# A change to a kernel

A Trainium2 kernel in Tile for eight cores. Each change is traced through the code before it is run; then its result is given, and at the end why.

## The reference

~~~python
import numpy as np
import jax
import jax.numpy as jnp
def _softmax(x, axis=-1):
    return jax.nn.softmax(x, axis=axis)
def _gelu(x):
    return jax.nn.gelu(x, approximate=True)
def _silu(x):
    return jax.nn.silu(x)
def _sigmoid(x):
    return jax.nn.sigmoid(x)
def _layernorm(x, axis=-1, eps=1e-05):
    m = jnp.mean(x, axis=axis, keepdims=True)
    v = jnp.var(x, axis=axis, keepdims=True)
    return (x - m) / jnp.sqrt(v + eps)
def _scatter_add(tgt, idx, src, axis=0):
    return tgt.at[idx].add(src)
def _segment_sum(src, seg, n):
    return jax.ops.segment_sum(src, seg, n)
kernel_name = 'mk_adaln_d1_jaxref_r8_9ac680'
def setup_float32(seed: int=0):
    np.random.seed(seed)
    _w = jnp.asarray
    def _L0_attn_setup():
        import jax, jax.numpy as jnp
        import numpy as np
        B, S, D = (1, 512, 128)
        H, W = (16, 64)
        HD = D // H
        key = jax.random.key(0)
        k1, k2, k3 = jax.random.split(key, 3)
        x = jax.random.normal(k1, (B, S, D), dtype=jnp.float32)
        w_qkv = jax.random.normal(k2, (D, 3 * D), dtype=jnp.float32) * 0.02
        w_out = jax.random.normal(k3, (D, D), dtype=jnp.float32) * 0.02
        return {'x': x, 'w_qkv': w_qkv, 'w_out': w_out}
    _L0_attn_in = _L0_attn_setup()
    def _L0_ffn_setup():
        import jax, jax.numpy as jnp
        import numpy as np
        DIM = 128
        HID = 352
        E = 8
        TOPK = 2
        B, S = (4, 128)
        key = jax.random.key(0)
        k_x, k_g, k1, k2, k3 = jax.random.split(key, 5)
        scale_d = 1.0 / np.sqrt(DIM)
        scale_h = 1.0 / np.sqrt(HID)
        return {'x': jax.random.normal(k_x, (B, S, DIM), dtype=jnp.float32), 'Wg': jax.random.normal(k_g, (E, DIM), dtype=jnp.float32) * scale_d, 'W1': jax.random.normal(k1, (E, HID, DIM), dtype=jnp.float32) * scale_d, 'W3': jax.random.normal(k3, (E, HID, DIM), dtype=jnp.float32) * scale_d, 'W2': jax.random.normal(k2, (E, DIM, HID), dtype=jnp.float32) * scale_h}
    _L0_ffn_in = _L0_ffn_setup()
    _L0_c = _w((lambda *s: np.random.randn(*s).astype(np.float32) * 0.05)(8, 128))
    _L0_wmod = _w((lambda *s: np.random.randn(*s).astype(np.float32) * 0.05)(128, 6 * 128) * 128 ** (-0.5))
    _d = {'L0_attn_x': _L0_attn_in['x'], 'L0_attn_w_qkv': _L0_attn_in['w_qkv'], 'L0_attn_w_out': _L0_attn_in['w_out'], 'L0_ffn_Wg': _L0_ffn_in['Wg'], 'L0_ffn_W1': _L0_ffn_in['W1'], 'L0_ffn_W3': _L0_ffn_in['W3'], 'L0_ffn_W2': _L0_ffn_in['W2'], 'L0_c': _L0_c, 'L0_wmod': _L0_wmod}
    _x0 = _d['L0_attn_x']
    _d['L0_attn_x'] = jax.random.normal(jax.random.fold_in(jax.random.key(0), 1), (8, 256, 128), dtype=_x0.dtype)
    del _x0
    return _d
def reference_float32(L0_attn_x, L0_attn_w_qkv, L0_attn_w_out, L0_ffn_Wg, L0_ffn_W1, L0_ffn_W3, L0_ffn_W2, L0_c, L0_wmod):
    def _L0_attn_ref(x, w_qkv, w_out):
        import jax, jax.numpy as jnp
        import numpy as np
        B, S, D = (1, 512, 128)
        H, W = (16, 64)
        HD = D // H
        b, s, d = x.shape
        qkv = x @ w_qkv
        q, k, v = jnp.split(qkv, 3, axis=-1)
        to_heads = lambda t: t.reshape(b, s, H, HD).transpose(0, 2, 1, 3)
        q, k, v = map(to_heads, (q, k, v))
        C = s // W
        qc = q.reshape(b, H, C, W, HD)
        kc = k.reshape(b, H, C, W, HD)
        vc = v.reshape(b, H, C, W, HD)
        zero = jnp.zeros_like(kc[:, :, :1])
        k_prev = jnp.concatenate([zero, kc[:, :, :-1]], axis=2)
        v_prev = jnp.concatenate([jnp.zeros_like(vc[:, :, :1]), vc[:, :, :-1]], axis=2)
        kcat = jnp.concatenate([k_prev, kc], axis=3)
        vcat = jnp.concatenate([v_prev, vc], axis=3)
        scores = jnp.einsum('bhcqd,bhckd->bhcqk', qc, kcat) / HD ** 0.5
        wq = jnp.arange(W)
        jk = jnp.arange(2 * W)
        ci = jnp.arange(C)
        causal = wq[:, None] + W >= jk[None, :]
        valid = ci[:, None, None] * W + jk[None, None, :] - W >= 0
        mask = causal[None] & valid
        scores = jnp.where(mask[None, None], scores, -jnp.inf)
        attn = jax.nn.softmax(scores, axis=-1)
        out = jnp.einsum('bhcqk,bhckd->bhcqd', attn, vcat)
        out = out.reshape(b, H, s, HD).transpose(0, 2, 1, 3).reshape(b, s, d)
        return out @ w_out
    def _L0_ffn_ref(x, Wg, W1, W3, W2):
        import jax, jax.numpy as jnp
        import numpy as np
        DIM = 128
        HID = 352
        E = 8
        TOPK = 2
        B, S = (4, 128)
        Bsz, Ssz, D = x.shape
        xt = x.reshape(Bsz * Ssz, D)
        scores = xt @ Wg.T
        top_vals, top_idx = jax.lax.top_k(scores, TOPK)
        weights = jax.nn.softmax(top_vals, axis=-1)
        h1 = jnp.einsum('td,ehd->teh', xt, W1)
        h3 = jnp.einsum('td,ehd->teh', xt, W3)
        expert_out = jnp.einsum('teh,edh->ted', jax.nn.silu(h1) * h3, W2)
        idx = top_idx[:, :, None]
        sel = jnp.take_along_axis(expert_out, idx, axis=1)
        out = jnp.sum(sel * weights[:, :, None], axis=1)
        return out.reshape(Bsz, Ssz, D)
    x = L0_attn_x
    mod = (_silu(L0_c) @ L0_wmod).reshape(L0_c.shape[0], 6, 1, -1)
    sa, ca, ga, sb, cb, gb = (mod[:, 0], mod[:, 1], mod[:, 2], mod[:, 3], mod[:, 4], mod[:, 5])
    ga = (2 * (ga >= 0) - 1) * jnp.maximum(jnp.abs(ga), 0.25)
    gb = (2 * (gb >= 0) - 1) * jnp.maximum(jnp.abs(gb), 0.25)
    h = _layernorm(x, axis=-1) * (1 + ca) + sa
    x = x + ga * _L0_attn_ref(h, L0_attn_w_qkv, L0_attn_w_out)
    h = _layernorm(x, axis=-1) * (1 + cb) + sb
    x = x + gb * _L0_ffn_ref(h, L0_ffn_Wg, L0_ffn_W1, L0_ffn_W3, L0_ffn_W2)
    return x
_drawn_inputs = setup_float32
def setup_float32(seed=0):
    import zlib
    import numpy as np
    out = dict(_drawn_inputs(seed))
    spreads = {}
    factors = {'L0_attn_w_qkv': 8.0, 'L0_attn_w_out': 8.0}
    for name, (base, spread) in spreads.items():
        noise = np.random.default_rng([zlib.crc32(name.encode()), seed]).standard_normal(out[name].shape)
        drawn = base * np.exp(spread * noise) if base else spread * noise
        out[name] = jnp.asarray(drawn.astype(out[name].dtype))
    for name, factor in factors.items():
        out[name] = (out[name] * factor).astype(out[name].dtype)
    return out
def setup_inputs():
    return {k: jnp.asarray(v).astype(jnp.bfloat16) for k, v in setup_float32(0).items()}
def reference(**inputs):
    out = reference_float32(**{k: v.astype(jnp.float32) for k, v in inputs.items()})
    return jax.tree.map(lambda v: v.astype(jnp.bfloat16), out)
~~~

## The kernel

This version passes the check below.

~~~python
import concourse.bass as bass
import concourse.tile as tile
from concourse import mybir
BF = mybir.dt.bfloat16
F32 = mybir.dt.float32
ALU = mybir.AluOpType
AF = mybir.ActivationFunctionType
ET = mybir.EngineType
SH = ("core_a", "core_b", "hbm")
NEG = -1e30
CH = (1, 2, 0)
ORDER = """
ex0a gps:H wt20:G vps:F q1 sg wl2 ab m1b:A ex0b sc1b ad0:C wgT bc2 wl0 bc0 m1a:D sc1a vmA an0:F gab rec0
woutg att0 xid1:C xid0:G ex1b fill1:H op0 ex1a bn0 ag0 ad1:D ln0 rs0 rec1 an1:E xn0 c2 att1 fill6:H
xp0:D gb ws10 h20 fill1:H op1 ws20 bn1 c1P fm1:E rp0:D mx0 h1_01:F h1_03:A ag1 add1 table th0 ge0 pow1
ab_0 si_01 fe h1_00:B h1_05:H si_00 si_03 fm2:E wr0 wp00:D fi xn1 h1_04:F xp1:B wp01:E ws01 xw00 h21
ws00 h1_02:A si_05 h3_01:D xw01 rp1:B si_04 si_02 mx1 gt_01 th1 ge1 IF h3_02:H h3_00:E h3_04:F h3_05:A
h1_06:D ab_1 wr1 gt_05 y_01 cq_02 h1_09:H cp_00 cp_04 wp10:B si_06 h1_08:E si_09 dm_02 xw10 y_05 si_08
wp11:F xw11 ws11 h3_03:A h1_07:D ws21 si_07 h3_07:B pm_04 h1_11:H y_02 si_11 gt_03 pm_00 h3_06:E y_04
y_03 y_00 ob0 gt_07 h3_09:B h3_11:H h3_08:A cp_09 h1_10:G gt_06 gt_11 h3_10:E si_10 y_07 gt_08 y_11
pm_09 y_06 y_08 y_09 gt_10 y_10 ob1D
""".split()
def input_shard_spec():
    return {
        "L0_attn_x": (SH, None, None),
        "L0_c": (SH, None),
        "L0_ffn_W1": (SH, None, None),
        "L0_ffn_W3": (SH, None, None),
        "L0_ffn_W2": (SH, None, None),
    }
def kernel(tc, ins, outs):
    with tc.sbuf_pool(name="sb", bufs=1) as sb, \
         tc.tile_pool(name="ps", bufs=1, space=bass.MemoryType.PSUM) as pp:
        with tc.manual_schedule(engines={ET.PE, ET.Activation, ET.DVE, ET.Pool}):
            emit(tc, sb, pp, ins, outs[0])
def emit(tc, sb, pp, ins, out_d):
    nc = tc.nc
    V, S, G, T = nc.vector, nc.scalar, nc.gpsimd, nc.tensor
    x_d, c_d, wmod_d = ins["L0_attn_x"], ins["L0_c"], ins["L0_wmod"]
    wqkv_d, wout_d, wg_d = ins["L0_attn_w_qkv"], ins["L0_attn_w_out"], ins["L0_ffn_Wg"]
    w1_d, w3_d, w2_d = ins["L0_ffn_W1"], ins["L0_ffn_W3"], ins["L0_ffn_W2"]
    GRP = [list(range(8))]
    held = [None]
    def bank(tag, name, dt=F32):
        if tag == "keep":
            return held[0]
        k = "ABCDEFGH".index(tag)
        b = big[:, 512 * k:512 * k + 512]
        return b if dt == F32 else b.bitcast(dt)
    def st(shape, dt, name):
        return sb.tile(shape, dt, name=name)
    big = pp.tile([128, 4096], F32, name="big")
    def flat(a):
        return a.rearrange("p a b -> p (a b)")
    S.preload_act_table_set("natural_log_exp_and_others")
    x = st([128, 2, 128], BF, "x")
    nc.sync.dma_start(out=x[:], in_=x_d[0].rearrange("(t p) d -> p t d", p=128))
    ccol = st([128, 1], BF, "ccol")
    nc.scalar.dma_start(out=ccol[:], in_=c_d[:, :].rearrange("o p -> p o"))
    wmod = st([128, 768], BF, "wmod")
    nc.sync.dma_start(out=wmod[:], in_=wmod_d[:, :])
    wqkv = st([128, 384], BF, "wqkv")
    nc.scalar.dma_start(out=wqkv[:], in_=wqkv_d[:, :])
    zb = st([128, 256], BF, "zb")
    V.memset(zb[:], 0.0)
    ident = st([128, 128], BF, "ident")
    V.memset(ident[:], 0.0)
    G.affine_select(out=ident[:], in_=ident[:], compare_op=ALU.not_equal, fill=1.0, base=0,
                    pattern=[[-1, 128]], channel_multiplier=1)
    mk = st([128, 2, 64], BF, "mk")
    V.memset(mk[:], 0.0)
    G.affine_select(out=mk[64:128], in_=mk[64:128], compare_op=ALU.is_ge, fill=NEG, base=0,
                    pattern=[[0, 2], [1, 64]], channel_multiplier=-1)
    mk0 = st([128, 2, 64], BF, "mk0")
    G.tensor_copy(out=mk0[:], in_=mk[:])
    G.memset(mk0[0:64, 0, :], NEG)
    w1r = st([128, 3, 128], BF, "w1r")
    w3r = st([128, 3, 128], BF, "w3r")
    w2r = st([128, 384], BF, "w2r")
    for wr_, wd in ((w1r, w1_d), (w3r, w3_d)):
        V.memset(wr_[96:128], 0.0)
        nc.sync.dma_start(out=wr_[0:117], in_=wd[0, 0:351].rearrange("(p c) d -> p c d", c=3))
    V.memset(w2r[:, 352:384], 0.0)
    nc.sync.dma_start(out=w2r[:, 0:352], in_=w2_d[0])
    for wr_, wd in ((w1r, w1_d), (w3r, w3_d)):
        nc.sync.dma_start(out=wr_[117:118, 0, :], in_=wd[0, 351:352])
    wout = st([128, 128], BF, "wout")
    nc.sync.dma_start(out=wout[:], in_=wout_d[:, :])
    wgr = st([8, 128], BF, "wgr")
    nc.sync.dma_start(out=wgr[:], in_=wg_d[:, :])
    eps = st([128, 1], F32, "eps")
    V.memset(eps[:], 1e-5)
    wqv = st([128, 4, 4, 32], BF, "wqv")
    V.memset(wqv[:], 0.0)
    hT = st([128, 320], BF, "hT")
    V.memset(hT[:, 0:64], 0.0)
    kT = st([128, 320], BF, "kT")
    V.memset(kT[:, 0:64], 0.0)
    om = st([128, 4, 32], BF, "om")
    V.memset(om[:], 0.0)
    for j in range(4):
        V.memset(om[:, j, 8 * j:8 * j + 8], 1.0)
    mhalf = st([128, 1], F32, "mhalf")
    V.memset(mhalf[:], -0.5)
    vm = st([128, 4, 4, 4, 32], BF, "vm")
    G.memset(vm[:, 0:2], 0.0)
    G.memset(vm[:, 2:4], 0.0)
    def fill(n, tag, w=256):
        junk = bank(tag, "junk")
        for _ in range(n):
            T.matmul(junk[:, 0:w], lhsT=zb[:, 0:128], rhs=zb[:, 0:w], start=True, stop=True)
    pt = st([128, 2, 4, 2, 4, 64], BF, "pt")
    B = {}
    def mask(p, g, tag=None, dst=None):
        m = mk0 if p == 0 else mk
        if dst is None:
            dst = B["sp", p, g] = bank(tag, "sp%d" % g)
        T.matmul(dst[:].rearrange("p (c j w) -> p c j w", c=2, j=4), lhsT=ident[:],
                 rhs=m[:].unsqueeze(2).to_broadcast([128, 2, 4, 64]), start=True, stop=False,
                 skip_group_check=True)
    fill(48, "C", 20)
    mask(0, 0, "A")
    mask(0, 1, "B")
    mask(0, 2, "C")
    mask(0, 3, "D")
    fill(2, "E", 64)
    st1 = st([128, 2, 6], F32, "st1")
    mv1 = st([128, 2, 2], F32, "mv1")
    xn1 = st([128, 2, 128], BF, "xn1")
    ec = st([128, 1], F32, "ec")
    e1 = st([128, 1], F32, "e1")
    er = st([128, 1], F32, "er")
    sc1 = st([128, 1], BF, "sc1")
    sc = st([128, 128], BF, "sc")
    l1 = st([128, 2], F32, "l1")
    r1 = st([128, 2], F32, "r1")
    S.activation(ec[:], ccol[:], AF.Exp, scale=-1.0)
    for t in range(2):
        V.bn_stats(out=st1[:, t, :], in_=x[:, t, :])
        if t == 1:
            V.reciprocal(out=er[:], in_=e1[:])
        V.bn_aggr(out=mv1[:, t, :], in_=st1[:, t, :])
        if t == 0:
            V.tensor_scalar(out=e1[:], in0=ec[:], scalar1=1.0, scalar2=None, op0=ALU.add)
        S.activation(l1[:, t:t + 1], mv1[:, t, 1:2], AF.Ln, bias=eps[:])
        S.activation(r1[:, t:t + 1], l1[:, t:t + 1], AF.Exp, scale=-0.5)
    mps = bank("F", "mps")
    mcol = st([128, 4], F32, "mcol")
    for t in range(2):
        if t == 0:
            V.tensor_tensor(out=sc1[:], in0=ccol[:], in1=er[:], op=ALU.mult)
        V.tensor_scalar(out=xn1[:, t, :], in0=x[:, t, :], scalar1=mv1[:, t, 0:1], scalar2=r1[:, t:t + 1],
                        op0=ALU.subtract, op1=ALU.mult)
    for k, j in enumerate((0, 3, 1, 4)):
        T.matmul(mps[:, k:k + 1], lhsT=wmod[:, 128 * j:128 * j + 128], rhs=sc1[:], start=True, stop=True)
    S.copy(mcol[:, 0:2], mps[:, 0:2])
    S.activation(mcol[:, 2:4], mps[:, 2:4], AF.Identity, bias=1.0)
    xt = [bank("G", "xt0", BF), bank("H", "xt1", BF)]
    for t in range(2):
        T.transpose(xt[t][:, 0:128], xn1[:, t, :], ident[:])
        fill(2, "E", 64)
    for t in range(2):
        V.tensor_scalar(out=hT[:, 64 + 128 * t:192 + 128 * t], in0=xt[t][:, 0:128], scalar1=mcol[:, 2:3],
                        scalar2=mcol[:, 0:1], op0=ALU.mult, op1=ALU.add)
    for j in range(4):
        G.tensor_copy(out=wqv[:, j, :, 8 * j:8 * j + 8],
                      in_=wqkv[:, 0:128].rearrange("p (g k) -> p g k", k=32)[:, :, 8 * j:8 * j + 8])
    G.tensor_tensor(out=sc[:], in0=ccol[:, 0:1].to_broadcast([128, 128]), in1=er[:, 0:1].to_broadcast([128, 128]),
                    op=ALU.mult)
    qv = [st([128, 4, 128], BF, "qv%d" % t) for t in range(2)]
    wloc = st([128, 3, 384], BF, "wloc")
    wall = st([128, 3, 8, 384], BF, "wall")
    wcast = tc.collective(replica_groups=GRP, shared_outs=[wall[:]], sems=3)
    cc = wcast.__enter__()
    def bcast(i):
        cc.remote_dma_broadcast_einops(wall[:, i], wloc[:, i], remote_sem=cc.sems[i], repeat="R p f -> S p R f")
        cc.wait_inc(cc.sems[i], 16, acquire=[wall[:, i]])
        if i == CH[-1]:
            wcast.__exit__(None, None, None)
    w2v = w2r[:].rearrange("p (k c) -> p c k", c=3)
    def wt(i, o):
        T.transpose(o[:, 0:128], w1r[:, i, :], ident[:])
        T.transpose(o[:, 128:256], w3r[:, i, :], ident[:])
        T.transpose(o[:, 256:384], w2v[:, i, :], ident[:])
    def kproj(t, kps):
        T.matmul(kps[:, 0:128], lhsT=wqkv[:, 128:256], rhs=hT[:, 64 + 128 * t:192 + 128 * t],
                 start=True, stop=True)
    def qproj(t, j, o):
        T.matmul(o, lhsT=wqv[:, j].rearrange("p g k -> p (g k)"), rhs=hT[:, 64 + 128 * t:192 + 128 * t],
                 start=True, stop=True)
    q0b = bank("G", "q0b")
    q0a = bank("F", "q0a")
    kps = bank("E", "kps")
    for j in range(2):
        qproj(0, j, q0a[:, 128 * j:128 * j + 128])
    kproj(0, kps[:, 0:128])
    for j in range(2):
        qproj(0, 2 + j, q0b[:, 128 * j:128 * j + 128])
    wtA = bank("H", "wtA", BF)
    wt(1, wtA[:, 0:384])
    V.tensor_copy(out=qv[0][:, 0:2, :], in_=q0a[:, 0:256].rearrange("p (j w) -> p j w", j=2))
    S.copy(kT[:, 64:192], kps[:, 0:128])
    kproj(1, kps[:, 128:256])
    S.copy(qv[0][:, 2:4, :], q0b[:, 0:256].rearrange("p (j w) -> p j w", j=2))
    V.tensor_copy(out=wloc[:, 1, :], in_=wtA[:, 0:384])
    S.copy(kT[:, 192:320], kps[:, 128:256])
    bcast(1)
    qv4 = [a[:].rearrange("p j (c w) -> p j c w", w=64) for a in qv]
    atT = st([128, 2, 128], BF, "atT")
    rec = st([128, 2, 128], F32, "rec")
    lnd = st([128, 2, 128], F32, "lnd")
    def scores(p, gs):
        for ci in range(2):
            c = 2 * p + ci
            for g in gs:
                r = slice(32 * g, 32 * g + 32)
                T.matmul(B["sp", p, g][:, 256 * ci:256 * ci + 256].rearrange("p (j w) -> p j w", j=4),
                         lhsT=kT[r, 64 * c:64 * c + 128], rhs=qv4[p][r, :, ci, :], start=False, stop=True,
                         skip_group_check=True)
    def exps(p, g, n, b):
        S.activation(pt[:, p, g:g + n].rearrange("p g c j w -> p (g c j w)"), b, AF.Exp, scale=8.0 ** -0.5)
    def exp_pair(p, g, n):
        k = TAG[p, g]
        exps(p, g, n, big[:, 512 * k:512 * (k + n)])
    def den(p, tag):
        d = B["dn", p] = bank(tag, "den")
        for j in range(4):
            for g in range(4):
                T.matmul(d[32 * g:32 * g + 32, 0:128].rearrange("p (c w) -> p c w", c=2), lhsT=om[:, j, :],
                         rhs=pt[:, p, g, :, j, :], start=(j == 0), stop=(j == 3), skip_group_check=True,
                         tile_position=(0, 32 * g))
    def num(p, tag):
        n = B["nm", p] = bank(tag, "num")
        for ci in range(2):
            for j in range(4):
                for g in range(4):
                    T.matmul(n[32 * g:32 * g + 32, 64 * ci:64 * ci + 64], lhsT=vm[:, 2 * p + ci, j, g, :],
                             rhs=pt[:, p, g, ci, j, :], start=(j == 0), stop=(j == 3), skip_group_check=True,
                             tile_position=(0, 32 * g))
    TAG = {(0, 0): 0, (0, 2): 2}
    def mask_pair(g, tag):
        k = "ABCDEFGH".index(tag)
        TAG[1, g] = k
        mask(1, g, tag)
        mask(1, g + 1, "ABCDEFGH"[k + 1])
    def vproj(tag):
        vps = B["vps"] = bank(tag, "vps")
        for c in range(4):
            T.matmul(vps[:, 128 * c:128 * c + 128], lhsT=hT[:, 64 * c:64 * c + 128], rhs=wqkv[:, 256:384],
                     start=True, stop=True)
    def vmask(copy):
        vsrc = B["vps"][:].rearrange("p (c g k) -> p c g k", g=4, k=32)
        for j in range(4):
            copy(out=vm[:, :, j, :, 8 * j:8 * j + 8], in_=vsrc[:, :, :, 8 * j:8 * j + 8])
    def gproj(tag):
        gps = B["gps"] = bank(tag, "gps")
        T.matmul(gps[:, 0:128], lhsT=sc[:], rhs=wmod[:, 256:384], start=True, stop=True)
        T.matmul(gps[:, 128:256], lhsT=sc[:], rhs=wmod[:, 640:768], start=True, stop=True)
    def wtrans(tag):
        w = B["wt"] = bank(tag, "wt0", BF)
        wt(2, w[:, 0:384])
        wt(0, w[:, 384:768])
        T.transpose(w[:, 768:776], wgr[:], ident[0:8, 0:8])
    sg = st([128, 256], F32, "sg")
    ab = st([128, 256], F32, "ab")
    gab = st([128, 256], F32, "gab")
    gb = st([128, 128], BF, "gb")
    woutg = st([128, 128], BF, "woutg")
    wgT = st([128, 8], BF, "wgT")
    xn2 = st([128, 2, 128], BF, "xn2")
    h2T = st([128, 2, 128], BF, "h2T")
    xw = st([128, 2, 8, 128], BF, "xw")
    wps = st([128, 2, 2, 512], BF, "wps")
    sm = [st([128, 64], F32, "sm%d" % t) for t in range(2)]
    wr = st([128, 2, 8], BF, "wr")
    s1 = st([128, 12, 512], BF, "s1")
    gt = st([128, 12, 512], BF, "gt")
    h3s = st([128, 12, 512], BF, "h3s")
    w2g = st([128, 3, 8, 128], BF, "w2g")
    ob = st([128, 2, 128], BF, "ob")
    allo = [st([128, 8, 128], BF, "allo%d" % t) for t in range(2)]
    cf = st([128, 2, 2, 128], BF, "cf")
    one = st([128, 1], BF, "one")
    V.memset(one[:], 1.0)
    ff = st([128, 1], BF, "ff")
    fi = st([1, 1], mybir.dt.int32, "fi")
    def xid(t, tag):
        B["y", t] = bank(tag, "y") if tag else B["y", t]
        T.matmul(Y(t), lhsT=ident[:], rhs=x[:, t, :], start=True, stop=False, skip_group_check=True)
    def xid2(tag):
        b = bank(tag, "y")
        B["y", 0], B["y", 1] = b[:, 0:128], b[:, 128:256]
        T.matmul(b[:, 0:256], lhsT=ident[:], rhs=flat(x[:]), start=True, stop=False, skip_group_check=True)
    def Y(t):
        return B["y", t][:, 0:128]
    scores(0, range(4))
    qps1 = bank("E", "qps1")
    for j in range(4):
        qproj(1, j, qps1[:, 128 * j:128 * j + 128])
    OP = {}
    RD = {}
    def add(name, fn, *rd):
        OP[name] = fn
        RD[name] = rd
    add("ex0", lambda tag: exp_pair(0, 0, 4))
    for p in range(2):
        add("ex%da" % p, lambda tag, p=p: exp_pair(p, 0, 2))
        add("ex%db" % p, lambda tag, p=p: exp_pair(p, 2, 2))
    add("m1a", lambda tag: mask_pair(0, tag))
    add("m1b", lambda tag: mask_pair(2, tag))
    add("sc1a", lambda tag: scores(1, (0, 1)))
    add("sc1b", lambda tag: scores(1, (2, 3)))
    add("vps", vproj)
    add("gps", gproj)
    add("wt20", wtrans)
    add("q1", lambda tag: V.tensor_copy(out=qv[1][:], in_=qps1[:].rearrange("p (j w) -> p j w", j=4)))
    add("vm", lambda tag: vmask(V.tensor_copy), "vps")
    add("vmA", lambda tag: vmask(lambda out, in_: S.copy(out, in_)), "vps")
    add("sg", lambda tag: V.tensor_scalar(out=sg[:], in0=B["gps"][:, 0:256], scalar1=0.0, scalar2=0.5, op0=ALU.is_ge,
                                          op1=ALU.subtract), "gps")
    add("ab", lambda tag: V.tensor_tensor(out=ab[:], in0=B["gps"][:, 0:256], in1=sg[:], op=ALU.mult), "gps")
    add("gab", lambda tag: V.scalar_tensor_tensor(out=gab[:], in0=ab[:], scalar=0.125, in1=sg[:], op0=ALU.max,
                                                  op1=ALU.mult))
    add("woutg", lambda tag: V.scalar_tensor_tensor(out=woutg[:], in0=wout[:], scalar=4.0, in1=gab[:, 0:128],
                                                    op0=ALU.mult, op1=ALU.mult))
    add("gb", lambda tag: G.tensor_scalar(out=gb[:], in0=gab[:, 128:256], scalar1=4.0, scalar2=None, op0=ALU.mult))
    for c, o in ((2, 0), (0, 384)):
        add("wl%d" % c, lambda tag, c=c, o=o: V.tensor_copy(out=wloc[:, c, :], in_=B["wt"][:, o:o + 384]), "wt")
        add("wl%dA" % c, lambda tag, c=c, o=o: S.copy(wloc[:, c, :], B["wt"][:, o:o + 384]), "wt")
        add("bc%d" % c, lambda tag, c=c: bcast(c))
    add("wgT", lambda tag: V.tensor_scalar(out=wgT[:], in0=B["wt"][:, 768:776], scalar1=0.5, scalar2=None,
                                           op0=ALU.mult), "wt")
    add("xid", xid2)
    for t in range(2):
        add("xid%d" % t, lambda tag, t=t: xid(t, tag))
    add("table", lambda tag: S.preload_act_table_set("silu_and_others"))
    def h2_act(t):
        S.activation(h2T[:, t, :], B["xp", t][:, 0:128], AF.Identity, scale=mcol[:, 3:4], bias=mcol[:, 1:2])
    def xpose(t, tag):
        xp = B["xp", t] = bank(tag, "xp", BF)
        T.transpose(xp[:, 0:128], xn2[:, t, :], ident[:])
    def rproj(t, tag):
        rp = B["rp", t] = bank(tag, "rp")
        T.matmul(rp[:, 0:8], lhsT=h2T[:, t, :], rhs=wgT[:], start=True, stop=True)
    def wbc(t, i, tag):
        wp = bank(tag, "wp")
        B["wp", t, i] = wp
        for k in range(4):
            T.matmul(wp[:, 128 * k:128 * k + 128], lhsT=wr[:, t, 4 * i + k:4 * i + k + 1].to_broadcast([128, 128]),
                     rhs=ident[:], start=True, stop=True)
    def weigh(t, i, src):
        V.tensor_tensor(out=xw[:, t, 4 * i:4 * i + 4, :], in0=src.rearrange("p (e t) -> p e t", e=4),
                        in1=h2T[:, t, :].unsqueeze(1).to_broadcast([128, 4, 128]), op=ALU.mult)
    for t in range(2):
        def tile_ops(t, s, T_):
            add("ad" + T_, lambda tag: den(t, tag))
            add("an" + T_, lambda tag: num(t, tag))
            add("rec" + T_, lambda tag: V.reciprocal(out=rec[:, t, :], in_=B["dn", t][:, 0:128]), ("dn", t))
            add("lnd" + T_, lambda tag: S.activation(lnd[:, t, :], B["dn", t][:, 0:128], AF.Ln), ("dn", t))
            add("rece" + T_, lambda tag: S.activation(rec[:, t, :], lnd[:, t, :], AF.Exp, scale=-1.0))
            add("att" + T_, lambda tag: V.tensor_tensor(out=atT[:, t, :], in0=B["nm", t][:, 0:128], in1=rec[:, t, :],
                                                        op=ALU.mult), ("nm", t))
            add("op" + T_, lambda tag: T.matmul(Y(t), lhsT=atT[:, t, :], rhs=woutg[:], start=False, stop=True,
                                                skip_group_check=True))
            add("bn" + T_, lambda tag: V.bn_stats(out=s[:, 0:6], in_=Y(t)))
            add("ag" + T_, lambda tag: V.bn_aggr(out=s[:, 8:10], in_=s[:, 0:6]))
            add("ln" + T_, lambda tag: S.activation(s[:, 10:11], s[:, 9:10], AF.Ln, bias=eps[:]))
            add("rs" + T_, lambda tag: S.activation(s[:, 11:12], s[:, 10:11], AF.Exp, scale=-0.5))
            add("add" + T_, lambda tag: G.tensor_tensor(out=s[:, 10:11], in0=s[:, 9:10], in1=eps[:], op=ALU.add))
            add("pow" + T_, lambda tag: G.tensor_tensor(out=s[:, 11:12], in0=s[:, 10:11], in1=mhalf[:], op=ALU.pow))
            add("xn" + T_, lambda tag: V.tensor_scalar(out=xn2[:, t, :], in0=Y(t), scalar1=s[:, 8:9],
                                                       scalar2=s[:, 11:12], op0=ALU.subtract, op1=ALU.mult))
            add("xp" + T_, lambda tag: xpose(t, tag))
            add("h2" + T_, lambda tag: V.tensor_scalar(out=h2T[:, t, :], in0=B["xp", t][:, 0:128],
                                                       scalar1=mcol[:, 3:4], scalar2=mcol[:, 1:2], op0=ALU.mult,
                                                       op1=ALU.add), ("xp", t))
            add("h2" + T_ + "A", lambda tag: h2_act(t), ("xp", t))
            add("rp" + T_, lambda tag: rproj(t, tag))
            add("mx" + T_, lambda tag: V.max(out=s[:, 16:24], in_=B["rp", t][:, 0:8]), ("rp", t))
            add("th" + T_, lambda tag: S.activation(s[:, 24:25], s[:, 17:18], AF.Tanh, scale=-1.0, bias=s[:, 16:17]))
            add("ge" + T_, lambda tag: V.tensor_scalar(out=s[:, 40:48], in0=B["rp", t][:, 0:8], scalar1=s[:, 17:18],
                                                       scalar2=0.5, op0=ALU.is_ge, op1=ALU.mult), ("rp", t))
            add("ab_" + T_, lambda tag: V.scalar_tensor_tensor(out=s[:, 32:40], in0=B["rp", t][:, 0:8],
                                                               scalar=s[:, 16:17], in1=s[:, 40:48], op0=ALU.is_ge,
                                                               op1=ALU.subtract), ("rp", t))
            add("wr" + T_, lambda tag: V.scalar_tensor_tensor(out=wr[:, t, :], in0=s[:, 32:40], scalar=s[:, 24:25],
                                                              in1=s[:, 40:48], op0=ALU.mult, op1=ALU.add))
            for i in range(2):
                n = T_ + str(i)
                b = ("wp", t, i)
                add("wp" + n, lambda tag, i=i: wbc(t, i, tag))
                add("xw" + n, lambda tag, i=i, b=b: weigh(t, i, B[b][:]), b)
                add("xc" + n, lambda tag, i=i, b=b: S.copy(wps[:, t, i], B[b][:]), b)
                add("xm" + n, lambda tag, i=i: weigh(t, i, wps[:, t, i]))
            add("ob" + T_, lambda tag: (S.copy(ob[:, t, :], Y(t)), store(t)))
            add("ob" + T_ + "D", lambda tag: (V.tensor_copy(out=ob[:, t, :], in_=Y(t)), store(t)))
        tile_ops(t, sm[t], str(t))
    def store(t):
        with tc.collective(replica_groups=GRP, shared_outs=[allo[t][:]], sems=1) as cc:
            cc.remote_dma_broadcast_einops(flat(allo[t][:]), ob[:, t, :], remote_sem=cc.sems[0],
                                           repeat="R (a b) f -> S (R a) (b f)", sizes={"a": 16, "b": 8})
            cc.wait_inc(cc.sems[0], 16, acquire=[allo[t][:]])
        nc.sync.dma_start(out=out_d[:, 128 * t:128 * t + 128, :].rearrange("r (a b) d -> r a (b d)", a=16),
                          in_=flat(allo[t][:]))
    def scale_w2(i, hf):
        G.tensor_tensor(out=w2g[:, i, 4 * hf:4 * hf + 4], in0=wall[:, i, 4 * hf:4 * hf + 4, 256:384],
                        in1=gb[:].unsqueeze(1).to_broadcast([128, 4, 128]), op=ALU.mult)
    def h1_mm(k, t, hf, i, tag):
        h = bank(tag, "h1") if tag else B["h1", k]
        B["h1", k] = h
        for e in range(4):
            T.matmul(h[:, 128 * e:128 * e + 128], lhsT=wall[:, i, 4 * hf + e, 0:128], rhs=h2T[:, t, :],
                     start=True, stop=True)
    def h3_mm(k, t, hf, i, tag):
        h = bank(tag, "h3") if tag else B["h3", k]
        B["h3", k] = h
        for e in range(4):
            T.matmul(h[:, 128 * e:128 * e + 128], lhsT=wall[:, i, 4 * hf + e, 128:256], rhs=xw[:, t, 4 * hf + e, :],
                     start=True, stop=True)
    def y_mm(k, t, hf, i):
        for e in range(4):
            T.matmul(Y(t), lhsT=gt[:, k, 128 * e:128 * e + 128], rhs=w2g[:, i, 4 * hf + e, :], start=False, stop=True,
                     skip_group_check=True)
    for hf in range(2):
        for i in CH:
            add("ws%d%d" % (i, hf), lambda tag, i=i, hf=hf: scale_w2(i, hf))
    for k in range(12):
        def unit(k, t, hf, i):
            K = "_%02d" % k
            add("h1" + K, lambda tag: h1_mm(k, t, hf, i, tag))
            add("si" + K, lambda tag: S.activation(s1[:, k], B["h1", k][:], AF.Silu), ("h1", k))
            add("h3" + K, lambda tag: h3_mm(k, t, hf, i, tag))
            add("gt" + K, lambda tag: V.tensor_tensor(out=gt[:, k], in0=B["h3", k][:], in1=s1[:, k], op=ALU.mult),
                ("h3", k))
            for n in ("cp", "cq"):
                add(n + K, lambda tag: S.copy(h3s[:, k], B["h3", k][:]), ("h3", k))
            add("pm" + K, lambda tag: G.tensor_tensor(out=gt[:, k], in0=h3s[:, k], in1=s1[:, k], op=ALU.mult))
            add("dm" + K, lambda tag: V.tensor_tensor(out=gt[:, k], in0=h3s[:, k], in1=s1[:, k], op=ALU.mult))
            add("y" + K, lambda tag: y_mm(k, t, hf, i))
        unit(k, k // 6, k % 6 // 3, CH[k % 3])
    add("c1", lambda tag: V.tensor_scalar(out=cf[:, 0], in0=rec[:], scalar1=2.0 ** -60, scalar2=None, op0=ALU.is_ge))
    add("c2", lambda tag: V.tensor_scalar(out=cf[:, 1], in0=rec[:], scalar1=2.0 ** 60, scalar2=None, op0=ALU.is_le))
    add("c1P", lambda tag: G.tensor_scalar(out=cf[:, 0], in0=rec[:], scalar1=2.0 ** -60, scalar2=None, op0=ALU.is_ge))
    add("c2P", lambda tag: G.tensor_scalar(out=cf[:, 1], in0=rec[:], scalar1=2.0 ** 60, scalar2=None, op0=ALU.is_le))
    def count1(tag):
        b = B["fc"] = bank(tag, "fc")
        for k in range(4):
            T.matmul(b[:, 0:1], lhsT=cf[:, k // 2, k % 2, :], rhs=one[:], start=(k == 0), stop=(k == 3))
    def count2(tag):
        b = B["fd"] = bank(tag, "fd")
        T.matmul(b[0:1, 0:1], lhsT=ff[:], rhs=one[:], start=True, stop=True)
    add("fm1", count1)
    add("fe", lambda tag: V.tensor_scalar(out=ff[:], in0=B["fc"][:, 0:1], scalar1=512.0, scalar2=None,
                                          op0=ALU.is_equal), "fc")
    add("fm2", count2)
    add("fi", lambda tag: V.tensor_copy(out=fi[:], in_=B["fd"][0:1, 0:1]), "fd")
    am = st([128, 192], BF, "am")
    mq = st([128, 2, 192], F32, "mq")
    sq = st([128, 2, 2, 192], F32, "sq")
    mx = st([128, 2, 16], F32, "mx")
    nmd = st([128, 2, 512], BF, "nmd")
    om4 = st([128, 4, 4, 32], BF, "om4")
    ones = st([128, 128], BF, "ones")
    def safe_setup(tag):
        V.memset(am[:], 0.0)
        V.tensor_copy(out=am[:, 0:64], in_=mk[:, 0, :])
        V.memset(am[0:64, 64:128], NEG)
        V.memset(am[64:128, 128:192], NEG)
        b = bank(tag, "qk")
        T.matmul(b[:, 0:128], lhsT=am[:, 0:128], rhs=ident[:], start=True, stop=True)
        T.matmul(b[0:64, 128:192], lhsT=am[64:128, 128:192], rhs=ident[64:128, 64:128], start=True, stop=True)
        T.matmul(b[64:128, 128:192], lhsT=mk[64:128, 1, :], rhs=ident[64:128, 64:128], start=True, stop=True)
        for p in range(2):
            V.tensor_copy(out=mq[:, p, :], in_=b[:, 0:192])
        V.memset(mq[:, 0, 0:64], NEG)
        V.memset(ones[:], 1.0)
        V.tensor_copy(out=om4[:], in_=om[:].unsqueeze(2).to_broadcast([128, 4, 4, 32]))
    def safe_softmax(p, tags):
        for k in range(8):
            q = bank(tags[k % 2], "qm")
            for i in range(2):
                g, j = k // 2, 2 * (k % 2) + i
                r = slice(32 * g, 32 * g + 32)
                T.matmul(q[:, 192 * i:192 * i + 192], lhsT=qv[p][r, j, :], rhs=kT[r, 128 * p:128 * p + 192],
                         start=True, stop=True)
            V.tensor_tensor(out=sq[:, k % 2], in0=q[:, 0:384].rearrange("p (i k) -> p i k", i=2),
                            in1=mq[:, p:p + 1, :].to_broadcast([128, 2, 192]), op=ALU.add)
            V.tensor_reduce(out=mx[:, 0, 2 * k:2 * k + 2], in_=sq[:, k % 2], axis=mybir.AxisListType.X, op=ALU.max)
        V.tensor_scalar(out=mx[:, 1, :], in0=mx[:, 0, :], scalar1=-1.0, scalar2=None, op0=ALU.mult)
        for g in range(4):
            nd = nmd[:, g % 2].rearrange("p (c j w) -> p c j w", c=2, j=4)
            V.tensor_tensor(out=nd, in0=ident[:].rearrange("p (c w) -> p c w", c=2).unsqueeze(2)
                            .to_broadcast([128, 2, 4, 64]),
                            in1=mx[:, 1, 4 * g:4 * g + 4].unsqueeze(1).unsqueeze(3).to_broadcast([128, 2, 4, 64]),
                            op=ALU.mult)
            mask(p, g, tags[g % 2])
            scores(p, (g,))
            T.matmul(B["sp", p, g][:], lhsT=ones[:], rhs=nmd[:, g % 2], start=False, stop=True, skip_group_check=True)
            exps(p, g, 1, B["sp", p, g][:])
        dn, nm = bank(tags[0], "den"), bank(tags[1], "num")
        for j in range(4):
            T.matmul(dn[:].rearrange("p (g c w) -> p g c w", g=4, c=2), lhsT=om4[:, j].rearrange("p g k -> p (g k)"),
                     rhs=pt[:, p, :, :, j, :], start=(j == 0), stop=(j == 3), skip_group_check=True)
        for ci in range(2):
            for j in range(4):
                T.matmul(nm[:, 256 * ci:256 * ci + 256].rearrange("p (g w) -> p g w", g=4),
                         lhsT=vm[:, 2 * p + ci, j].rearrange("p g k -> p (g k)"), rhs=pt[:, p, :, ci, j, :],
                         start=(j == 0), stop=(j == 3), skip_group_check=True)
        for g in range(4):
            r = slice(32 * g, 32 * g + 32)
            V.reciprocal(out=rec[r, p, :], in_=dn[r, 128 * g:128 * g + 128])
            V.tensor_tensor(out=atT[r, p, :].rearrange("p (c w) -> p c w", c=2),
                            in0=nm[r, :].rearrange("p (c g w) -> p c g w", c=2, g=4)[:, :, g, :],
                            in1=rec[r, p, :].rearrange("p (c w) -> p c w", c=2), op=ALU.mult)
    BANKOP = {"xp0": ("xp", 0), "xp1": ("xp", 1), "rp0": ("rp", 0), "rp1": ("rp", 1)}
    for k in range(12):
        BANKOP["h1_%02d" % k] = ("h1", k)
        BANKOP["h3_%02d" % k] = ("h3", k)
    for k in range(4):
        BANKOP["wp%d%d" % (k // 2, k % 2)] = ("wp", k // 2, k % 2)
    def guard(done, todo, owner):
        flag = nc.values_load(fi[0:1, 0:1], engines=[ET.PE, ET.Activation, ET.DVE],
                              skip_runtime_bounds_check_because="only compared")
        late = {b for n in todo for b in RD.get(n, ())} | {"y0", "y1", "yb"}
        live = {tag for tag, b in owner.items() if b in late}
        free = [tag for tag in "ABCDEFGH" if tag not in live]
        first = ["op0", "op1", "bn0", "bn1", "ag0", "ag1", "ln0", "rs0", "ln1", "rs1", "table"]
        again = [n for n in done if n[:2] in ("xn", "xp", "h2", "rp", "mx", "th", "ge", "wr", "wp", "xw", "xc", "xm",
                                              "h1", "si", "h3", "gt", "cp", "cq", "pm", "dm", "y_") or n[:3] == "ab_"]
        assert "xn0" in done and "xn1" in done and "table" in done
        with tc.If(flag != 129):
            S.preload_act_table_set("natural_log_exp_and_others")
            safe_setup(free[0])
            for p in range(2):
                safe_softmax(p, free[:2])
            for t in range(2):
                xid(t, None)
            for n in first:
                OP[n](None)
            again = [n.replace("pm_", "dm_") for n in again]
            maker = {BANKOP[n]: n for n in again if n in BANKOP and BANKOP[n] not in late}
            held_by = {}
            for k, n in enumerate(again):
                if n in BANKOP:
                    if BANKOP[n] in late:
                        REDO[n](None)
                    continue
                for b in RD.get(n, ()):
                    if b in maker:
                        need = {c for m in again[k:] for c in RD.get(m, ())}
                        tag = next(f for f in free if held_by.get(f) not in need)
                        held_by[tag] = b
                        OP[maker.pop(b)](tag)
                OP[n](None)
    def redo_of(name, b):
        def run(tag):
            keep = B[b]
            save = held[0]
            held[0] = keep
            OP[name]("keep")
            held[0] = save
        return run
    REDO = {n: redo_of(n, b) for n, b in BANKOP.items()}
    names = [o.split(":")[0] for o in ORDER]
    owner = {}
    KEY = {"vps": "vps", "gps": "gps", "wt20": "wt", "xid": "yb", "xid0": "y0", "xid1": "y1", "fm1": "fc", "fm2": "fd"}
    KEY.update(BANKOP)
    for n, o in enumerate(ORDER):
        name, _, tag = o.partition(":")
        if name == "IF":
            guard(names[:n], names[n + 1:], owner)
        elif name.startswith("fill"):
            fill(int(name[4:]), tag)
        else:
            OP[name](tag or None)
            if tag:
                owner[tag] = KEY.get(name, name)
                if name in ("m1a", "m1b"):
                    owner["ABCDEFGH"["ABCDEFGH".index(tag) + 1]] = name
~~~

## The check

Each version is built for the chip and then run in the instruction-level simulator with its race detector on. The run must end, and the outputs must be finite and agree with the reference within bounds. A version can fail by a data race, a semaphore race, a deadlock, NaN or inf, wrong values, a read of memory that it has not written, or a refusal by the build. The simulator fills memory that was never written with NaN and refuses most reads of bytes that still belong to an earlier tile. Tile gives a tile its slot at its first write; tiles of one tag take their slots in the order in which the code first writes them, while other ready work may be reordered; a deadlock over slots is found when the kernel is built.

## Change 1, to the kernel above

~~~diff
--- before.py
+++ after.py
@@ -10,15 +10,15 @@
 NEG = -1e30
 CH = (1, 2, 0)
 ORDER = """
-ex0a gps:H wt20:G vps:F q1 sg wl2 ab m1b:A ex0b sc1b ad0:C wgT bc2 wl0 bc0 m1a:D sc1a vmA an0:F gab rec0
-woutg att0 xid1:C xid0:G ex1b fill1:H op0 ex1a bn0 ag0 ad1:D ln0 rs0 rec1 an1:E xn0 c2 att1 fill6:H
-xp0:D gb ws10 h20 fill1:H op1 ws20 bn1 c1P fm1:E rp0:D mx0 h1_01:F h1_03:A ag1 add1 table th0 ge0 pow1
-ab_0 si_01 fe h1_00:B h1_05:H si_00 si_03 fm2:E wr0 wp00:D fi xn1 h1_04:F xp1:B wp01:E ws01 xw00 h21
-ws00 h1_02:A si_05 h3_01:D xw01 rp1:B si_04 si_02 mx1 gt_01 th1 ge1 IF h3_02:H h3_00:E h3_04:F h3_05:A
-h1_06:D ab_1 wr1 gt_05 y_01 cq_02 h1_09:H cp_00 cp_04 wp10:B si_06 h1_08:E si_09 dm_02 xw10 y_05 si_08
-wp11:F xw11 ws11 h3_03:A h1_07:D ws21 si_07 h3_07:B pm_04 h1_11:H y_02 si_11 gt_03 pm_00 h3_06:E y_04
-y_03 y_00 ob0 gt_07 h3_09:B h3_11:H h3_08:A cp_09 h1_10:G gt_06 gt_11 h3_10:E si_10 y_07 gt_08 y_11
-pm_09 y_06 y_08 y_09 gt_10 y_10 ob1D
+ex0 wt20:H q1 wl0 m1a:F wl2 gps:E bc0 bc2 sc1a wgT vps:H ad0:A m1b:B sg ab xid0:E gab vmA ex1a sc1b
+an0:H rec0 woutg att0 fill3:D op0 bn0 gb ex1b ag0 ln0 xid1:H ad1:B rs0 an1:C rec1 att1 ws10 xn0 fill6:D
+op1 bn1 ag1 c2 xp0:C h20 ws21 c1P fill3:D fm1:B ln1 rs1 fe h1_00:C fm2:B h1_01:F rp0:G xn1 fi table
+xp1:A mx0 IF th0 h21 si_01 fill5:D rp1:A h1_02:B ge0 si_00 h3b_01:D mx1 si_02 ab_0 h1_10:G ge1 wr0 ws01
+ws20 h3b_00:F ab_1 th1 ws00 gt_01 h3b_02:A gt_00 h1_03:C wp01:D h1_08:B ws11 wr1 si_10 xw01 yb_01:F
+gt_02 si_08 yb_00 wp11:G xw11 si_03 h1_05:D h3_03:B h1_04:C yb_02 gt_03 h3_04:A h3_10:G si_05 si_04
+wp10:D h1_09:B cp_04 h3_05:C y_03 h1_07:A ya000 ya001 si_09 xw10 pm_04 h3_07:D ya002 h3_09:B y_04 gt_05
+si_07 cp_07 y_05 ya003 gt_10 ys00 h3_08:F h1_11:D gt_09 h1_06:G h3_11:A h3_06:C gt_08 y_10 pm_07 ob0
+y_07 si_11 si_06 gt_11 gt_06 y_09 y_08 y_11 y_06 ob1
 """.split()
 def input_shard_spec():
     return {
@@ -273,6 +273,7 @@
     wps = st([128, 2, 2, 512], BF, "wps")
     sm = [st([128, 64], F32, "sm%d" % t) for t in range(2)]
     wr = st([128, 2, 8], BF, "wr")
+    wf = st([128, 2, 8], F32, "wf")
     s1 = st([128, 12, 512], BF, "s1")
     gt = st([128, 12, 512], BF, "gt")
     h3s = st([128, 12, 512], BF, "h3s")
@@ -287,9 +288,11 @@
     def xid(t, tag):
         B["y", t] = bank(tag, "y") if tag else B["y", t]
         T.matmul(Y(t), lhsT=ident[:], rhs=x[:, t, :], start=True, stop=False, skip_group_check=True)
+    yboth = []
     def xid2(tag):
         b = bank(tag, "y")
         B["y", 0], B["y", 1] = b[:, 0:128], b[:, 128:256]
+        yboth.append(b[:, 0:256])
         T.matmul(b[:, 0:256], lhsT=ident[:], rhs=flat(x[:]), start=True, stop=False, skip_group_check=True)
     def Y(t):
         return B["y", t][:, 0:128]
@@ -339,6 +342,11 @@
     def xpose(t, tag):
         xp = B["xp", t] = bank(tag, "xp", BF)
         T.transpose(xp[:, 0:128], xn2[:, t, :], ident[:])
+    def weights(t, s):
+        V.scalar_tensor_tensor(out=wr[:, t, :], in0=s[:, 32:40], scalar=s[:, 24:25], in1=s[:, 40:48], op0=ALU.mult,
+                               op1=ALU.add)
+        if any(o.startswith("ya%d" % t) for o in ORDER):
+            S.copy(wf[:, t, :], wr[:, t, :])
     def rproj(t, tag):
         rp = B["rp", t] = bank(tag, "rp")
         T.matmul(rp[:, 0:8], lhsT=h2T[:, t, :], rhs=wgT[:], start=True, stop=True)
@@ -383,8 +391,7 @@
             add("ab_" + T_, lambda tag: V.scalar_tensor_tensor(out=s[:, 32:40], in0=B["rp", t][:, 0:8],
                                                                scalar=s[:, 16:17], in1=s[:, 40:48], op0=ALU.is_ge,
                                                                op1=ALU.subtract), ("rp", t))
-            add("wr" + T_, lambda tag: V.scalar_tensor_tensor(out=wr[:, t, :], in0=s[:, 32:40], scalar=s[:, 24:25],
-                                                              in1=s[:, 40:48], op0=ALU.mult, op1=ALU.add))
+            add("wr" + T_, lambda tag: weights(t, s))
             for i in range(2):
                 n = T_ + str(i)
                 b = ("wp", t, i)
@@ -411,16 +418,41 @@
         for e in range(4):
             T.matmul(h[:, 128 * e:128 * e + 128], lhsT=wall[:, i, 4 * hf + e, 0:128], rhs=h2T[:, t, :],
                      start=True, stop=True)
-    def h3_mm(k, t, hf, i, tag):
+    def h3_mm(k, t, hf, i, tag, weighted=True):
         h = bank(tag, "h3") if tag else B["h3", k]
         B["h3", k] = h
         for e in range(4):
-            T.matmul(h[:, 128 * e:128 * e + 128], lhsT=wall[:, i, 4 * hf + e, 128:256], rhs=xw[:, t, 4 * hf + e, :],
-                     start=True, stop=True)
+            T.matmul(h[:, 128 * e:128 * e + 128], lhsT=wall[:, i, 4 * hf + e, 128:256],
+                     rhs=xw[:, t, 4 * hf + e, :] if weighted else h2T[:, t, :], start=True, stop=True)
     def y_mm(k, t, hf, i):
         for e in range(4):
             T.matmul(Y(t), lhsT=gt[:, k, 128 * e:128 * e + 128], rhs=w2g[:, i, 4 * hf + e, :], start=False, stop=True,
                      skip_group_check=True)
+    acc = st([128, 2, 2, 128], F32, "acc")
+    accb = st([128, 2, 2, 128], BF, "accb")
+    begun = set()
+    def y_raw(k, t, hf, i, tag):
+        if tag:
+            B["yE", t, hf] = bank(tag, "yE")
+        first = (t, hf) not in begun
+        begun.add((t, hf))
+        for e in range(4):
+            T.matmul(B["yE", t, hf][:, 128 * e:128 * e + 128], lhsT=gt[:, k, 128 * e:128 * e + 128],
+                     rhs=w2g[:, i, 4 * hf + e, :], start=first and e == 0, stop=True, skip_group_check=True)
+    def y_acc(t, hf, e):
+        src = B["yE", t, hf][:, 128 * e:128 * e + 128]
+        w = wf[:, t, 4 * hf + e:4 * hf + e + 1]
+        if e == 0:
+            V.tensor_scalar(out=acc[:, t, hf], in0=src, scalar1=w, scalar2=None, op0=ALU.mult)
+        else:
+            V.scalar_tensor_tensor(out=acc[:, t, hf] if e < 3 else accb[:, t, hf], in0=src, scalar=w,
+                                   in1=acc[:, t, hf], op0=ALU.mult, op1=ALU.add)
+    for t in range(2):
+        for hf in range(2):
+            for e in range(4):
+                add("ya%d%d%d" % (t, hf, e), lambda tag, t=t, hf=hf, e=e: y_acc(t, hf, e), ("yE", t, hf))
+            add("ys%d%d" % (t, hf), lambda tag, t=t, hf=hf: T.matmul(Y(t), lhsT=ident[:], rhs=accb[:, t, hf], start=False,
+                                                                     stop=True, skip_group_check=True))
     for hf in range(2):
         for i in CH:
             add("ws%d%d" % (i, hf), lambda tag, i=i, hf=hf: scale_w2(i, hf))
@@ -430,6 +462,8 @@
             add("h1" + K, lambda tag: h1_mm(k, t, hf, i, tag))
             add("si" + K, lambda tag: S.activation(s1[:, k], B["h1", k][:], AF.Silu), ("h1", k))
             add("h3" + K, lambda tag: h3_mm(k, t, hf, i, tag))
+            add("h3b" + K, lambda tag: h3_mm(k, t, hf, i, tag, False))
+            add("yb" + K, lambda tag: y_raw(k, t, hf, i, tag))
             add("gt" + K, lambda tag: V.tensor_tensor(out=gt[:, k], in0=B["h3", k][:], in1=s1[:, k], op=ALU.mult),
                 ("h3", k))
             for n in ("cp", "cq"):
@@ -515,7 +549,7 @@
     BANKOP = {"xp0": ("xp", 0), "xp1": ("xp", 1), "rp0": ("rp", 0), "rp1": ("rp", 1)}
     for k in range(12):
         BANKOP["h1_%02d" % k] = ("h1", k)
-        BANKOP["h3_%02d" % k] = ("h3", k)
+        BANKOP["h3_%02d" % k] = BANKOP["h3b_%02d" % k] = ("h3", k)
     for k in range(4):
         BANKOP["wp%d%d" % (k // 2, k % 2)] = ("wp", k // 2, k % 2)
     def guard(done, todo, owner):
@@ -526,15 +560,20 @@
         free = [tag for tag in "ABCDEFGH" if tag not in live]
         first = ["op0", "op1", "bn0", "bn1", "ag0", "ag1", "ln0", "rs0", "ln1", "rs1", "table"]
         again = [n for n in done if n[:2] in ("xn", "xp", "h2", "rp", "mx", "th", "ge", "wr", "wp", "xw", "xc", "xm",
-                                              "h1", "si", "h3", "gt", "cp", "cq", "pm", "dm", "y_") or n[:3] == "ab_"]
+                                              "h1", "si", "h3", "gt", "cp", "cq", "pm", "dm", "y_", "yb", "ya", "ys") or n[:3] == "ab_"]
         assert "xn0" in done and "xn1" in done and "table" in done
         with tc.If(flag != 129):
             S.preload_act_table_set("natural_log_exp_and_others")
             safe_setup(free[0])
             for p in range(2):
                 safe_softmax(p, free[:2])
-            for t in range(2):
-                xid(t, None)
+            if "xid" in done:
+                T.matmul(yboth[0], lhsT=ident[:], rhs=flat(x[:]), start=True, stop=False, skip_group_check=True)
+            else:
+                xid(0, None)
+                xid(1, None)
+            begun.clear()
+            assert all(YE[n] in late for n in again if n in YE)
             for n in first:
                 OP[n](None)
             again = [n.replace("pm_", "dm_") for n in again]
@@ -562,9 +601,11 @@
         return run
     REDO = {n: redo_of(n, b) for n, b in BANKOP.items()}
     names = [o.split(":")[0] for o in ORDER]
+    YE = {"yb_%02d" % k: ("yE", k // 6, k % 6 // 3) for k in range(12)}
     owner = {}
     KEY = {"vps": "vps", "gps": "gps", "wt20": "wt", "xid": "yb", "xid0": "y0", "xid1": "y1", "fm1": "fc", "fm2": "fd"}
     KEY.update(BANKOP)
+    KEY.update(YE)
     for n, o in enumerate(ORDER):
         name, _, tag = o.partition(":")
         if name == "IF":
~~~

### Trace

1. The hunks, in order.
- ORDER is rewritten. It brings in `ex0`, `h3b_00..02`, `yb_00..02`, `ya000..ya003` and `ys00`, gives most ops new bank tags, swaps the order of `bc0` and `bc2`, and moves the IF.
- `wf` [128,2,8] F32 is added.
- `yboth` records the joint Y slice.
- `weights` replaces the `wr` lambda and may copy `wr` to `wf` on ScalarE.
- `h3_mm` gains `weighted`.
- `acc`, `accb`, `y_raw`, `y_acc` and the `ya`/`ys` ops are added.
- `h3b` and `yb` are registered, and BANKOP covers `h3b`.
- `guard` gets new prefixes, an `xid` branch, `begun.clear()` and an assert.
- `YE` enters KEY.

2. Banks before the guard. `ex0` reads A to D (2048 columns), after which those banks may be rewritten.
- E: `qps1` is read by `q1`, then `gps:E`; `sg ab` read it before `xid0:E`.
- H: `wt20:H` is read by `wl0`, `wl2` and `wgT`, then `vps:H`; `vmA` reads it before `an0:H`, and `att0` reads before `xid1:H`.
- F,G: `m1a:F` masks both, `sc1a` adds, `ex1a` reads with `TAG[1,0]`=5.
- B,C: `m1b:B`, `sc1b`, `ex1b`, then `ad1:B` and `an1:C`.
- A: `ad0:A`, `rec0`, then `xp1:A`.

No reader is overtaken. All of these are slices of the one tile `big`, whose accesses Tile orders.

3. Up to the IF: `xp0:C` follows `att1`, and `h1_00:C` follows `h20`. `fm1:B` follows `rec1`, and `fm2:B` follows `fe`. `fm1` has both `c2` and `c1P` before it. `ln1 rs1` precede `table`, so Ln and Exp run under the first activation set. `xn1` follows `rs1`.

4. Guard: are two free banks left? At the IF the owners are A `("xp",1)`, B `"fd"`, C `("h1",0)`, E `y0`, F `("h1",1)`, G `("rp",0)`, H `y1`; within `ORDER` D had only fills up to there. The todo list reads xp1 (`h21`), both h1 banks and rp0 (`ge0`), so `free` is [B, D], which is what `free[:2]` needs. `fi` has already read B.

In `again`, only `xp0` belongs to a bank that is not late. `h20` triggers `OP["xp0"]("B")`; the other bank makers go through REDO into their kept banks. `xid` is absent, so `xid(0, None)` and `xid(1, None)` run. No `yb` is in `done`, so the assert is vacuous. Both paths end with the silu set loaded.

5. After the IF, bank by bank.
- A: `h21`, then `rp1`; `mx1 ge1 ab_1` before `h3b_02:A`; `gt_02` before `h3_04:A`; `cp_04` before `h1_07:A`; `si_07` before `h3_11:A`.
- B: `h1_02`/`si_02`, `h1_08`/`si_08`, `h3_03`/`gt_03`, `h1_09`/`si_09`, `h3_09`/`gt_09`.
- C: `si_00`, `h1_03`/`si_03`, `h1_04`/`si_04`, `h3_05`/`gt_05`, `h3_06`/`gt_06`.
- D: `h3b_01`/`gt_01`, `wp01`/`xw01`, `h1_05`/`si_05`, `wp10`/`xw10`, `h3_07`/`cp_07`, `h1_11`/`si_11`.
- F: `si_01`, `h3b_00`/`gt_00`, `yb_01` through `ya003`, then `h3_08`.
- G: `ab_0`, `h1_10`/`si_10`, `wp11`/`xw11`, `h3_10`/`gt_10`, `h1_06`/`si_06`.

Every trip is read before reuse.

6. Accumulation in F. `yb_01` comes first: `start=first and e == 0` clears the bank's bits once; e=1..3 find clear bits and overwrite. `yb_00` and `yb_02` carry `start=False` and add at all four column blocks. The Trainium skill's PSUM page states exactly this: a first_mm clears the whole bank's bits on the quadrants it writes, later matmuls without it overwrite where clear and add where set. E and H receive no other start after their `xid`, so Y keeps its bits.

7. Is every operand written first? `yb_01` uses `w2g[:,2,0:4]` (`ws20`), `yb_00` uses `ws10`, `yb_02` uses `ws00`; all precede. `y_03`, `y_04` and `y_05` have `ws11`, `ws21` and `ws01`. `h3_03..05` read only `xw[:,0,4:8]`, filled by `xw01`; the unweighted half reads `h2T`, so the absent `xw00` is not needed. Tile 1 has `xw10` and `xw11`. `wf[:,0]` is written in `wr0`, because "ya000" matches `startswith("ya0")`; `wf[:,1]` is never read.

8. Arithmetic: expert e of half 0 sums over i in column block e, then is multiplied by `wf[:, 0, e]`, one weight per token partition. e=0 writes `acc`, e=1 and e=2 update it, e=3 writes `accb`. `ys00` adds it through `ident` before `ob0`. The weight factors out of the linear h3 path, so the value is that of the old path apart from bf16 rounding. Each `y_acc` has one PSUM tensor and one SBUF tensor, with an F32 scalar. For tile 1, y_06 to y_11 all precede `ob1`. Missing units: none.

9. `bc0 bc2`: `CH` stays (1, 2, 0), and `bcast` closes the collective with `if i == CH[-1]:`. So `bc0` broadcasts, waits and calls `wcast.__exit__`; `bc2` then uses `cc` and `cc.sems[2]` after the exit. Do the printed lines make that illegal? Each broadcast has its own semaphore, its own `wall[:, i]` slice and its own `wait_inc(..., 16, acquire=...)`, so counts and bytes do not mix. `wloc[:, 2]` is written by `wl2` before `bc2`. The `store` collectives come far later. What the exit does is not printed and the Trainium skill does not say; a builder check or early release of the semaphores would fail here. This stays open.

10. Space grows by 64 + 2048 + 1024 bytes per partition; the big tiles (`wall` 18 KiB, three of 12 KiB) leave ample room.

11. Weighing: banks, bits, operands and guard all close on printed lines. The riskiest new access is `bc2` after `wcast.__exit__`; the closest thing to a closing line is its own `cc.wait_inc(cc.sems[i], 16, acquire=[wall[:, i]])`. If the exit is more than bookkeeping, a build refusal is likeliest. The forecast is a pass, with that doubt kept.

Verdict before the run: it passes the check (chance of passing: 64 in 100).

### Result

The version passed the check.

## Why change 1 passed

A near version gave wrong values:

~~~text
AssertionError: relative error 2.528608e-02 > 2e-2
assert 0.025286083536692115 < 0.02
~~~

From that version to this one:

~~~diff
--- before.py
+++ after.py
@@ -289,7 +289,9 @@
         B["y", t] = bank(tag, "y") if tag else B["y", t]
         T.matmul(Y(t), lhsT=ident[:], rhs=x[:, t, :], start=True, stop=False, skip_group_check=True)
+    yboth = []
     def xid2(tag):
         b = bank(tag, "y")
         B["y", 0], B["y", 1] = b[:, 0:128], b[:, 128:256]
+        yboth.append(b[:, 0:256])
         T.matmul(b[:, 0:256], lhsT=ident[:], rhs=flat(x[:]), start=True, stop=False, skip_group_check=True)
     def Y(t):
@@ -437,5 +439,5 @@
         for e in range(4):
             T.matmul(B["yE", t, hf][:, 128 * e:128 * e + 128], lhsT=gt[:, k, 128 * e:128 * e + 128],
-                     rhs=w2g[:, i, 4 * hf + e, :], start=first, stop=True, skip_group_check=True)
+                     rhs=w2g[:, i, 4 * hf + e, :], start=first and e == 0, stop=True, skip_group_check=True)
     def y_acc(t, hf, e):
         src = B["yE", t, hf][:, 128 * e:128 * e + 128]
@@ -566,6 +568,9 @@
             for p in range(2):
                 safe_softmax(p, free[:2])
-            for t in range(2):
-                xid(t, None)
+            if "xid" in done:
+                T.matmul(yboth[0], lhsT=ident[:], rhs=flat(x[:]), start=True, stop=False, skip_group_check=True)
+            else:
+                xid(0, None)
+                xid(1, None)
             begun.clear()
             assert all(YE[n] in late for n in again if n in YE)
~~~

The likeliest place to break is the first use of bank F as `yE`, in the call `yb_01`. The Trainium skill's PSUM page gives the rule: a `first_mm` matmul clears the written-bits of the whole 2 KiB bank on the quadrants it writes, and a later matmul overwrites where a bit is clear and adds where it is set. Here `start=first and e == 0` starts only block 0. Blocks 1 to 3 find clear bits and overwrite, and `yb_00` and `yb_02` then add in all four blocks.

The near version had `start=first`, and `first` is computed once per call, so all four matmuls of `yb_01` started. After the fourth, only block 3 kept its bits. `yb_00` therefore overwrote blocks 0, 1 and 2, and the share of chunk `CH[1]`, which is 2, was lost for three experts of tile 0's first half. That loss is finite and partial, which fits `relative error 2.528608e-02 > 2e-2`.

The other two hunks are inert here on the main path: `xid` is not in `ORDER`, and the `else` branch issues the same `xid(0, None)` and `xid(1, None)`.

The trace in hindsight. The forecast was right. Step 6 decided it: one start in the bank, three overwrites, then adds. That is exactly the place where the near version failed, although step 11 ranked another access as riskiest.

Step 9 is false at "`bc0` broadcasts, waits and calls": by default `cc.wait_inc` only declares a count of 16 and executes nothing itself, and later accesses of `wall[:, i]` wait for it.

Step 9's doubt about `bc2` after `wcast.__exit__` rested on unprinted lines. The result settles it for this build and the simulator; the near version's shown diff leaves that order alone, and it failed only by values. On a chip: not run. The bank list, the guard's free banks B and D, and the space figures recount correctly.

To carry over. When several column blocks of one PSUM bank on the same quadrants accumulate in turn across separate calls, so that each is still to be added to after the others are written, check that only the first of these matmuls carries the start flag, since each further start clears the bits of blocks already written on those quadrants. Follow the second call's bits block by block.
